# A change to a kernel

A Trainium2 kernel in raw Bass for eight cores. Each change is traced through the code before it is run; then its result is given, and at the end why.

## The inputs

From the reference program:

~~~python
kernel_name = 'mk_decoder_preln_d1_seqx_r4_3db0e2'
~~~

The reference program's inputs, by name, type and shape, before any split over the cores:

~~~text
x: float32 [8, 512, 512]
ctx_2048: float32 [8, 64, 512]
itok_BxS_0_1023: int32 [8, 512]
L0_attn_wq: float32 [512, 512]
L0_attn_wk: float32 [512, 256]
L0_attn_wv: float32 [512, 256]
L0_attn_wo: float32 [512, 512]
L0_xattn_W_kvc: float32 [512, 128]
L0_xattn_W_dq: float32 [512, 192]
L0_xattn_W_uq: float32 [192, 2048]
L0_xattn_W_qr: float32 [192, 1024]
L0_xattn_W_uk: float32 [128, 2048]
L0_xattn_W_kr: float32 [128, 64]
L0_xattn_W_uv: float32 [128, 2048]
L0_xattn_W_o: float32 [2048, 512]
L0_ffn_w_gate: float32 [2048, 512]
L0_ffn_w_up: float32 [2048, 512]
L0_ffn_w_down: float32 [512, 2048]
~~~

## The kernel

This version passes the check below. Parts that the changes do not touch are left out, as marked.

~~~python
from contextlib import ExitStack
import concourse.bass as bass
from concourse import mybir
P = 128
F32 = mybir.dt.float32
F32R = mybir.dt.float32r
BF16 = mybir.dt.bfloat16
F8 = mybir.dt.float8e4
I32 = mybir.dt.int32
ALU = mybir.AluOpType
ACT = mybir.ActivationFunctionType
AX = mybir.AxisListType
NCORES = 8
S, D = 512, 512
NT, KC = S // P, D // P
# ... lines 16 to 18 left out
LATENT = (slice(0, P), slice(P, QC))
F = 2048
FC, FG = F // P, F // 512
EPS = 1e-5
NEG = -1e30
MAGIC = 12582912.0
SELF_SCALE = float(HD) ** -0.5
X_SCALE = float(P + R) ** -0.5
C512 = float(D) ** -0.5
C2048 = float(F) ** -0.5
STACKED = 6 * 16
MAX_JOBS = [(4 * (n // 8) + 2 * (n % 2), n % 8 // 2, 2 + 2 * (n % 3)) for n in range(32)]
BESIDE = [("values", 0, 0), ("values", 0, 1), ("values", 1, 0), ("values", 1, 1),
          ("keys", 0, 0, 0), ("keys", 0, 0, 1), ("keys", 0, 1, 0), ("keys", 0, 1, 1),
          ("keys", 1, 0, 0), ("keys", 1, 0, 1), ("keys", 1, 1, 0), ("keys", 1, 1, 1),
          ("vT", 0, 0), ("vT", 0, 1), ("vT", 1, 0), ("vT", 1, 1),
          ("values", 2, 0), ("values", 2, 1), ("values", 3, 0), ("values", 3, 1),
          ("warm", 0), ("none",), ("outputs", 0), ("warm", 1), ("outputs", 1), ("warm", 0), ("warm", 0),
          ("outputs", 2), ("warm", 1), ("outputs", 3), ("warm", 0), ("warm", 0)]
OUTPUTS_AT = [2, 6, 10, 14]
SUMS_AT = [3, 7, 11]
SIGNS_AT = [23, 26, 29]
MAXIMA_AT = 2
WEIGHED = [6, 0, 6, 0]
TOTAL_BANK = [7, 0, 5]
FRONT_BANK = [7, 6, 0, 7]
GATE_BANK = [1, 3, 1, 3]
UP_BANK = [2, 4, 2, 4]
# ... lines 47 to 52 stand in the diff
in_iota in_seg in_wo in_wdq in_wqr0 in_wqr1 in_rope_x in_had in_ffn0 in_ffn1 in_ffn2 in_ffn3 stack0a stack0b stack1a stack1b stack2a stack2b rows_in store
const_ones xq_hi xq_lo wq_hi wq_lo wq_lo2 kd_zero ident_b mv rstd xn xt_ps xt proj v_ps vw rope_m rope_c rope_h rope_l
kv_ps kv kr_ps kr kd kT_ps kT vT_ps vT ak_ps ak ak_twice vo_ps vo
signs magic wabs wtot_ps wtot scaled gated ternary downed
smax_ps smax nms nmt_ps nmt st_ps probs low_sum high_sum pv den at wo_ps x1
dq_ps qc qc_lo wqr_hi wqr_lo ak_hi ak_lo vp_hi vp_lo xr_ps xcs sc_ps masked centred xexp xden xprob pt_ps ptx ptx_lo xo_ps x2 maskt ks_ones
had_ps fsc gdiag fround fint fintT_ps fintT gate_ps up_ps sg silu hid
xt_lo had2_ps hcopy pair halves across f2sc f2round f2int
f2round_tail f2int_tail f2intT_ps f2intT f2intT_tail down_ps y dve_step pool_step
""".split()
def block_kernel(nc, x, seg, ctxT, wq, wk, wv, wo, wkvc, wdq, wuqT, wqr, wuk, wkr2, wkrs2, wuv, wox,
                 gateT, upT, downT, had, rope_self, rope_cross, krope, iota, ident, out):
    ctx = ExitStack()
    with ctx:
        base, end = 16512, 229344
        at_byte = [base]
        def room(size):
            start = at_byte[0]
            at_byte[0] += (size + 31) // 32 * 32
            assert at_byte[0] <= end, at_byte[0] - end
            return start
        def place(name, shape, dt, offset=None):
            size = {F32: 4, F32R: 4, I32: 4, BF16: 2, F8: 1}[dt]
# ... lines 76 to 79 left out
        wq_sb = place("wq_sb", [P, KC, D], F32, A_W)
        wk_sb = place("wk_sb", [P, KC, G * HD], F32, A_W + 8192)
        wv_sb = place("wv_sb", [P, KC, G * HD], F32, A_W + 12288)
        wo_sb = place("wo_sb", [P, KC, D], F32, A_W)
        wqr1 = place("wqr1", [P, H * R], F32, A_W + 12288)
        A_ROT = room(16384)
        rot = place("rot", [P, 4, S], F32, A_ROT)
        parts = place("parts", [P, 4, S], F32R, A_ROT + 8192)
        had_sb = place("had_sb", [P, KC, D], F32R, A_ROT)
        down_w = place("down_w", [P, FC, D], F8, A_ROT + 8192)
# ... lines 90 to 98 left out
        xcur = place("xcur", [P, NT, D], F32)
# ... lines 100 to 113 left out
        f2s = place("f2s", [P, NT, 8], F32)
# ... lines 115 to 120 left out
        A_Q, A_K, A_V, A_P, A_XT, A_XN = (room(n) for n in (32768, 16384, 4096, 16384, 8192, 4096))
# ... lines 122 to 142 left out
        wq_hi = place("wq_hi", [P, KC, D], F32R, A_ST + 16384)
        wq_lo = place("wq_lo", [P, KC, D], F32R, A_ST + 24576)
        aT = place("aT", [P, KC, S], F32, A_XT)
        xn = place("xn", [P, 2, D], F32, A_XN)
        rows = place("rows", [H, S], F32R, A_XN)
        rcp = place("rcp", [P, S], F32, A_XN + 2048)
        vp = place("vp", [P, HP, D], F32, A_VP)
# ... lines 150 to 156 left out
        wox_sb = [place(f"wox_sb{n}", [P, 2, D], F32, at) for n, at in enumerate(
# ... lines 158 to 174 left out
        vp_hi = place("vp_hi", [P, HP, D], F32R, A_P)
        vp_lo = place("vp_lo", [P, HP, D], F32R, A_VP)
        ropex_sb = place("ropex_sb", [P, 2, S], F32, A_K + 8192)
        xT3 = place("xT3", [P, KC, P], F32R, A_K + 12288)
        fv = place("fv", [P, D], F32, A_K + 14336)
        xT3_lo = place("xT3_lo", [P, KC, P], F32R, A_V)
        fq = place("fq", [P, D], BF16, A_V + 2048)
        gdiag = place("gdiag", [P, P], F32, A_V + 3072)
        gsc = place("gsc", [P, 2, P], F32, A_W + 8192)
        fqT = place("fqT", [P, 2, KC, P], BF16, A_W + 9216)
        sg = place("sg", [P, 2, 512], F32, A_Q + 8192)
        sgate = place("sgate", [P, 2, 512], F32, A_Q + 12288)
        hid = [place(f"hid{n}", [P, FC, P], F32, (A_P, A_K)[n]) for n in range(2)]
        hx = [place(f"hx{n}", [P, FC, P], F32, (A_P + 8192, A_Q + 16384)[n]) for n in range(2)]
        hy = [place(f"hy{n}", [P, FC, P], F32, (A_ST, A_XT)[n]) for n in range(2)]
        fv2 = place("fv2", [P, F], F32, A_Q)
        f2q = place("f2q", [P, 2, F], BF16, A_VP)
        f2qT = place("f2qT", [P, FC, P], BF16, A_Q + 28672)
        ps = ctx.enter_context(nc.psum_tensor("ps", [P, 8, 512], F32))
        sems = {n: ctx.enter_context(nc.semaphore(n)) for n in SEMAPHORES}
        ternary_w = (gate_w, up_w, down_w)
        block = ctx.enter_context(nc.Block())
        def integers_ready(t, half):
            if t < NT - 1 or half:
                return "f2int", 2 * t + half + 1 if t < NT - 1 else 2 * t + 1
            return "f2int_tail", 1
        def transposed_ready(t, half):
# ... lines 202 to 207 stand in the diff
        def _(sp):
            def load(name, *pairs):
                for dst, src in pairs:
                    sp.dma_start(dst, src).then_inc(sems[name], 16)
            def load_ffn(n, quarters=range(4)):
                w = (gateT, upT, downT)[n].rearrange("(c p) n -> p c n", p=P)
                to = wst[:, :].rearrange("p (c n) -> p c n", n=w.shape[2])
                for quarter in quarters:
                    if n == 1:
                        sp.wait_ge(sems["gated"], quarter + 1)
                    elif n == 2:
                        sp.wait_ge(sems["ternary"], quarter + 1)
                    c = slice(w.shape[1] // 4 * quarter, w.shape[1] // 4 * (quarter + 1))
                    load(f"in_ffn{quarter}", (to[:, c, :], w[:, c, :]))
            def load_wox(p):
                load(f"in_wox{p}", (wox_sb[p][:, :, :],
                                    wox[2 * P * p:2 * P * (p + 1), :].rearrange("(u p) n -> p u n", p=P)))
            def stack(j, half, done):
                dst = ks[:, 4 * half:4 * half + 4, :] if j == 0 else qs[:, G * (j - 1) + 4 * half:G * (j - 1) + 4 * half + 4, :]
                src = slice(64 * half, 64 * half + 64)
                kinds = (0, 0, 1) if j == 0 else (0, 1, 0)
                for kind in range(2):
                    sp.wait_ge(sems["rope_l" if kind else "rope_h"], 2 * j + 2)
                    for c in range(3):
                        if kinds[c] != kind:
                            continue
                        for odd in range(2):
                            r0 = 32 * c + 16 * odd
                            sp.dma_start(dst[r0:r0 + 16, :, :].bitcast(F32),
                                         parts_of[j][src, 2 * kind + odd, :].bitcast(F32)).then_inc(sems[done], 16)
            load("in_ident", (ident_f[:, :], ident))
            for t in range(NT):
                load(f"x_in{t}", (xcur[:, t, :], x[t * P:(t + 1) * P, :]))
# ... lines 241 to 262 left out
            sp.wait_ge(sems["kT_ps"], 2)
            load_wox(0)
            load_wox(1)
            sp.wait_ge(sems["vT_ps"], 2)
            load_wox(2)
            load_wox(3)
            sp.wait_ge(sems["ak_ps"], 4)
            load_ffn(0, (0,))
            sp.wait_ge(sems["rope_m"], 12)
            load_wox(4)
            sp.wait_ge(sems["v_ps"], NT)
            load_wox(5)
            load_ffn(0, (1,))
            sp.wait_ge(sems["stack2a"], STACKED)
            sp.wait_ge(sems["stack2b"], STACKED)
            load_ffn(0, (2,))
            load_wox(6)
            load_wox(7)
            load_ffn(0, (3,))
            load("in_wo", (wo_sb[:, :, :], wo.rearrange("(c p) n -> p c n", p=P)))
            sp.wait_ge(sems["vo_ps"], 5)
            sp.wait_ge(sems["ak"], 4)
            sp.dma_start(ak1[QC - P:P, :], ak1[0:QC - P, :]).then_inc(sems["ak_twice"], 16)
            load("in_wdq", (wdq_sb[:, :, :].rearrange("p c n -> p (c n)"), wdq))
            sp.wait_ge(sems["vo_ps"], HP)
            load("in_wqr0", (wqr0[:, :], wqr[0:P, :]))
            load_ffn(1, (0, 1, 2))
            sp.wait_ge(sems["pv"], 4 * KC)
            sp.wait_ge(sems["den"], KC)
            load("in_wqr1", (wqr1[:, :], wqr[P:2 * P, :]))
            load_ffn(1, (3,))
            sp.wait_ge(sems["st_ps"], 2 * H)
# ... lines 295 to 303 stand in the diff
            def take(*banks):
                need = {}
                for b in banks:
                    if b in reader:
                        name, k = reader[b]
                        need[name] = max(need.get(name, k), k)
                for name, k in need.items():
                    pe.wait_ge(sems[name], k)
            def transposes_of_xn(n, b):
                pe.wait_ge(sems["xn"], n + 1)
                take(b)
                for c in range(KC):
                    mm = pe.transpose(ps[:, b, c * P:(c + 1) * P], xn[:, n % 2, c * P:(c + 1) * P], ident_f[:, :])
                mm.then_inc(sems["xt_ps"], 1)
                reader[b] = ("xt", n + 1) if n < 8 else ("xt_lo", n - 7)
            def warm_up(count, b):
                take(b)
                for _ in range(count):
                    pe.matmul(ps[:, b, 0:P], ones[:, :], ones[:, :], start=True, stop=True)
            def project_keys(odd, half):
                pe.wait_ge(sems["xt"], 2 * half + 2)
                pe.wait_ge(sems["in_wk"], 16)
                q = slice(256 * half, 256 * half + 256)
# ... lines 327 to 329 left out
                if half:
                    mm.then_inc(sems["proj"], 1)
                    reader[2 + odd] = ("rope_m", 4)
            def project(j, odds=(0, 1)):
                pe.wait_ge(sems["xq_lo"], 2)
                pe.wait_ge(sems["wq_lo" if j == 1 else "wq_lo2"], 1)
                for odd in odds:
                    b = 2 + 2 * j + odd
                    take(b)
                    cols = slice((2 * j - 2 + odd) * P, (2 * j - 1 + odd) * P)
                    for c in range(KC):
                        mm = three_products(ps[:, b, :], wq_hi[:, c, cols], wq_lo[:, c, cols], xq_hi[:, c, :], xq_lo[:, c, :],
                                            c == 0, c == KC - 1)
                    mm.then_inc(sems["proj"], 1)
                    reader[b] = ("rope_m", 4 * j + 4)
            def latent_context():
# ... lines 346 to 349 left out
                reader[7] = ("kv", 1)
            def rotary_keys():
# ... lines 352 to 355 left out
                reader[1] = ("kr", 1)
            def by_heads(w, name, half, b, heads=range(8)):
                if 0 in heads:
                    pe.wait_ge(sems["in_wuk" if name == "kT" else "in_wuv"], 16)
                    take(b)
                for u in heads:
                    mm = pe.matmul(ps[:, b, u * LK:(u + 1) * LK], w[:, 8 * half + u, :], kvT[:, :], start=True, stop=True)
                if 7 in heads:
                    mm.then_inc(sems[name + "_ps"], 1)
                    reader[b] = (name, half + 1)
            def keys_of_latent_queries(half, m, heads):
                if heads == 0:
                    pe.wait_ge(sems[f"in_wuqT{half}"], 16)
                    pe.wait_ge(sems["kT"], half + 1)
                    take(m)
# ... lines 371 to 374 left out
                if heads:
                    mm.then_inc(sems["ak_ps"], 1)
                    reader[m] = ("ak", 2 * half + m + 1)
            def values_to_outputs(p, b):
# ... lines 379 to 381 left out
                take(b)
# ... lines 383 to 386 left out
                reader[b] = ("vo", p + 1)
            def sum_weights(n):
                pe.wait_ge(sems["wabs"], 4 * n + 4)
                b = TOTAL_BANK[n]
                take(b)
                pe.matmul(ps[:, b, 0:4], ones[:, :], wabs[:, n, :], start=True, stop=True).then_inc(sems["wtot_ps"], 1)
                reader[b] = ("wtot", n + 1)
            def values(t, chunks=range(KC)):
                b = t % 2
                if 0 in chunks:
                    pe.wait_ge(sems["in_wv"], 16)
                    take(b)
# ... lines 399 to 401 left out
                if KC - 1 in chunks:
                    mm.then_inc(sems["v_ps"], 1)
                    reader[b] = ("vw", t + 1)
            def scores_for_max(n):
                h, t, b0 = MAX_JOBS[n]
                take(b0, b0 + 1)
                for u in range(2):
                    mm = pe.matmul(ps[:, b0 + u, :], qs[0:96, h + u, t * P:(t + 1) * P], ks[0:96, h // 2, :],
                                   start=True, stop=True)
                    reader[b0 + u] = ("smax", n + 1)
                mm.then_inc(sems["smax_ps"], 1)
            def maxima_to_rows(hg):
                pe.wait_ge(sems["nms"], hg + 1)
                take(0)
# ... lines 416 to 418 left out
                reader[0] = ("nmt", hg + 1)
            def scores(j):
                pair, kt, b0 = 2 * (j // 8) + j % 2, j % 8 // 2, 2 + 2 * (j % 2)
                take(b0, b0 + 1)
                for u in range(2):
                    mm = pe.matmul(ps[:, b0 + u, :], ks[0:98, pair, kt * P:(kt + 1) * P], qs[0:98, 2 * pair + u, :],
                                   start=True, stop=True)
                    reader[b0 + u] = ("probs", j + 1)
                mm.then_inc(sems["st_ps"], 1)
            def weigh(c, kt):
                b = WEIGHED[c]
                if kt == 0:
                    take(b)
# ... lines 432 to 438 left out
                reader[b] = ("at", c + 1)
            def denominators(c, part=0, parts=1):
                b = WEIGHED[c] + 1
                if part == 0:
                    take(b)
                    pe.wait_ge(sems["low_sum"], 2 * c + (2 if parts == 1 else 1))
                    pe.wait_ge(sems["high_sum"], 2 * c + (2 if parts == 1 else 1))
                for strip in range(4):
                    cols = slice(512 * (strip % 2), 512 * (strip % 2) + 512)
                    p = pt[(8 * c + 2 * part + 2 + strip // 2) % 8][:, cols] if part else psum[:, strip // 2, cols]
                    mm = pe.matmul(ps[HD * strip:HD * (strip + 1), b, :], ones[:, 0:HD], p, start=part == 0,
                                   stop=part == parts - 1, tile_position=(0, HD * strip))
                if part == parts - 1:
                    mm.then_inc(sems["den"], 1)
                    reader[b] = ("at", c + 1)
            def project_out(t, chunks):
                take(t + 2)
# ... lines 456 to 458 left out
                if KC - 1 in chunks:
                    mm.then_inc(sems["wo_ps"], 1)
                    reader[t + 2] = ("x1", t + 1)
                else:
                    reader.pop(t + 2, None)
            def latent_queries(half):
                take(6, 7)
                for i in range(2):
                    t = 2 * half + i
                    pe.wait_ge(sems["xt"], 4 + t + 1)
                    for m in range(2):
# ... lines 470 to 472 left out
                        if i:
                            mm.then_inc(sems["dq_ps"], 1)
                            reader[6 + m] = ("qc_lo", 2 * half + m + 1)
# ... lines 476 to 479 left out
            def latent_products(to, pairs, stop=False):
                for n, (a, b) in enumerate(pairs):
                    mm = pe.matmul(to, a, b, start=n == 0, stop=stop and n == len(pairs) - 1)
                return mm
            def rope_queries(half):
# ... lines 485 to 487 left out
                for p in range(HP):
                    m = HP * half + p
                    b = m % 4
                    take(b)
                    q = slice(256 * half, 256 * half + 256)
                    cols = slice(p * P, (p + 1) * P)
                    mm = latent_products(ps[:, b, 0:256],
                                         ((wqr_hi[0][:, cols], qc[0][:, q]), (wqr_hi[0][:, cols], qc_lo[:, q]),
                                          (wqr_lo[0][:, cols], qc[0][:, q]), (wqr_hi[1][:, cols], qc[1][:, q]),
                                          (wqr_lo[1][:, cols], qc[1][:, q])), True)
                    mm.then_inc(sems["xr_ps"], 1)
                    reader[b] = ("xcs", m + 1)
            def cross_scores(t):
                pe.wait_ge(sems["ak_lo"], 2)
                q = slice(t * P, t * P + P)
                ql = slice((t % 2) * P, (t % 2) * P + P)
                for hb in range(2):
                    b = 4 + 2 * (t % 2) + hb
                    take(b)
                    cols = slice(512 * hb, 512 * hb + 512)
                    latent_products(ps[:, b, :],
                                    ((qc[0][:, q], ak_hi[0][:, cols]), (qc[0][:, q], ak_lo[0][:, cols]),
                                     (qc_lo[:, q], ak_hi[0][:, cols]), (qc[1][:, q], ak_hi[1][:, cols]),
                                     (qc[1][:, q], ak_lo[1][:, cols])))
# ... lines 512 to 517 left out
                    reader[b] = ("masked", t + 1)
                mm.then_inc(sems["sc_ps"], 1)
            def cross_transposes(t):
                pe.wait_ge(sems["xprob"], t + 1)
                for hb in range(2):
                    take(hb)
# ... lines 524 to 528 left out
                    reader[hb] = ("ptx_lo", 2 * t + hb + 1)
            def cross_out(t, pairs=range(HP)):
                b = 2 + t % 2
                if 0 in pairs:
                    take(b)
# ... lines 534 to 539 left out
                if HP - 1 in pairs:
                    mm.then_inc(sems["xo_ps"], 1)
                    reader[b] = ("x2", t + 1)
            def ffn_rotate(t):
                b = FRONT_BANK[t]
                take(b)
# ... lines 546 to 550 left out
                reader[b] = ("fround", t + 1)
            def ffn_integers(t):
                b = FRONT_BANK[t]
                take(b)
# ... lines 555 to 561 left out
                reader[b] = ("fintT", t + 1)
            def ffn_gate_up(t, groups):
                pe.wait_ge(sems["fintT"], t + 1)
                for g in groups:
                    for b, w, sem, user in ((GATE_BANK[g], gate_w, "gate_ps", "sg"), (UP_BANK[g], up_w, "up_ps", "hid")):
                        take(b)
# ... lines 568 to 573 left out
                        reader[b] = (user, FG * t + g + 1)
            def ffn_hidden_rotate(t, groups):
                for g in groups:
                    b = HIDDEN_BANK[g]
                    take(b)
                    pe.wait_ge(sems["hid"], FG * t + g + 1)
                    for u in range(4):
                        mm = pe.matmul(ps[:, b, u * P:(u + 1) * P], hid[t % 2][:, 4 * g + u, :],
                                       had_sb[:, 0, 0:P].bitcast(F32), start=True, stop=True)
                    mm.then_inc(sems["had2_ps"], 1)
                    reader[b] = ("pair" if g % 2 else "hcopy", 2 * t + g // 2 + 1)
            def ffn_down_transposes(t, halves):
                for half in halves:
                    b = DOWN_T_BANK[t][half]
                    take(b)
                    wait_for(pe, *integers_ready(t, half))
                    for c in range(8):
                        k = 8 * half + c
                        mm = pe.transpose(ps[:, b, :].bitcast(BF16)[:, c * P:(c + 1) * P],
                                          f2q[:, t % 2, k * P:(k + 1) * P], ident_b[:, :])
                    mm.then_inc(sems["f2intT_ps"], 1)
                    reader[b] = transposed_ready(t, half)
# ... lines 596 to 609 stand in the diff
            for t in range(NT):
                transposes_of_xn(t, t % 2)
                if t < 2:
                    warm_up(2, 7)
                if t == 2:
                    project_keys(0, 0)
            project_keys(1, 0)
            for odd in range(2):
                project_keys(odd, 1)
            project(1)
            latent_context()
            project(2, (0,))
            rotary_keys()
            project(2, (1,))
            for half in range(2):
                by_heads(wuk_sb, "kT", half, half)
            warm_up(10, 6)
            pe.wait_ge(sems["stack0a"], STACKED)
            pe.wait_ge(sems["stack1a"], STACKED)
            for n in range(32):
                if n == 8:
                    pe.wait_ge(sems["stack1b"], STACKED)
# ... lines 632 to 706 left out
            cross_out(2)
            pe.wait_ge(sems["in_had"], 16)
            ffn_rotate(0)
            transposes_of_xn(9, FRONT_BANK[1])
            cross_out(3, range(4))
            pe.wait_ge(sems["ident_b"], 1)
            ffn_integers(0)
            ffn_rotate(1)
            cross_out(3, range(4, HP))
            pe.wait_ge(sems["gated"], 4)
            pe.wait_ge(sems["ternary"], 4)
            for n in range(FG * NT + 2):
                t, g = divmod(n, FG)
                if t < NT:
                    ffn_gate_up(t, (g,))
                if n >= 2:
                    ffn_hidden_rotate((n - 2) // FG, ((n - 2) % FG,))
                if g == (2 if t else 1) and t + 1 < NT:
                    ffn_integers(t + 1)
                if g == 1 and t + 2 < NT:
                    transposes_of_xn(8 + t + 2, FRONT_BANK[t + 2])
                if g == 3 and t + 2 < NT:
# ... lines 729 to 735 stand in the diff
            warm_up(8, HIDDEN_BANK[2])
            ffn_down_transposes(2, (0, 1))
            ffn_down(2)
            ffn_down_transposes(3, (0, 1))
            ffn_down(3)
        @block.scalar
        def _(act):
            def copy_out(name, k, to, b, cols=512):
                act.wait_ge(sems[name + "_ps"], k)
                act.copy(to, ps[0:to.shape[0], b, 0:cols]).then_inc(sems[name], 1)
            def evacuate_xt(n, b, to):
                act.wait_ge(sems["xt_ps"], n + 1)
                act.copy(to, ps[:, b, :].rearrange("p (c q) -> p c q", c=KC)).then_inc(sems["xt"], 1)
            def high_parts(j):
                for odd in range(2):
                    act.wait_ge(sems["rope_c"], 2 * j + odd + 1)
                    act.copy(parts_of[j][:, odd, :], rot[:, 2 * odd, :]).then_inc(sems["rope_h"], 1)
            def signs(n, quarter):
                act.wait_ge(sems[f"in_ffn{quarter}"], 16 * (n + 1))
                cols = slice(F * quarter, F * (quarter + 1))
                w = ternary_w[n][:, :, :].rearrange("p c n -> p (c n)")[:, cols]
                act.activation(w, wst[:, cols], ACT.Sign, saturate=False).then_inc(sems["signs"], 1)
            def sums(n, quarter):
                act.wait_ge(sems["signs"], 4 * n + quarter - 3)
                cols = slice(F * quarter, F * (quarter + 1))
                act.activation(wst[:, cols], wst[:, cols], ACT.Abs, accum_out=wabs[:, n, quarter:quarter + 1]
                               ).then_inc(sems["wabs"], 1)
            def magnitudes(n, quarter):
                act.wait_ge(sems[f"in_ffn{quarter}"], 16 * (n + 1))
                cols = slice(F * quarter, F * (quarter + 1))
                w = ternary_w[n][:, :, :].rearrange("p c n -> p (c n)")[:, cols]
                act.activation(w, wst[:, cols], ACT.Abs, saturate=False, accum_out=wabs[:, n, quarter:quarter + 1]
                               ).then_inc(sems["wabs"], 1)
            def rounded_signs(n, quarter):
# ... lines 770 to 773 left out
                cols = slice(F * quarter, F * (quarter + 1))
                w = ternary_w[n][:, :, :].rearrange("p c n -> p (c n)")[:, cols]
                act.activation(w, wst[:, cols], ACT.Sign, bias=unmagic[:, :], saturate=False
# ... lines 777 to 820 left out
            def ffn_intT(t):
                act.wait_ge(sems["fintT_ps"], t + 1)
                if t > 1:
                    act.wait_ge(sems["sg"], FG * (t - 1))
                    act.wait_ge(sems["up_ps"], FG * (t - 1))
# ... lines 826 to 828 left out
            def ffn_silu(t, groups):
                for g in groups:
                    n = FG * t + g
# ... lines 832 to 835 left out
            def copy_pair(t, half):
                act.wait_ge(sems["had2_ps"], FG * t + 2 * half + 1)
# ... lines 838 to 841 left out
            def ffn_round2(t):
                act.wait_ge(sems["f2sc"], t + 1)
                for half in range(2) if t < NT - 1 else (1,):
                    cols = slice(1024 * half, 1024 * half + 1024)
                    act.activation(fv2[:, cols], hy[t % 2][:, 8 * half:8 * half + 8, :].rearrange("p u q -> p (u q)"),
                                   ACT.Copy, bias=MAGIC, scale=f2s[:, t, 2:3]).then_inc(sems["f2round"], 1)
            def ffn_integers2(t):
                for half in range(2) if t < NT - 1 else (1,):
                    cols = slice(1024 * half, 1024 * half + 1024)
# ... lines 851 to 853 left out
                    act.activation(f2q[:, t % 2, cols], fv2[:, cols], ACT.Copy, bias=-MAGIC).then_inc(sems["f2int"], 1)
            def ffn_int2T(t):
                for half in range(2) if t < NT - 1 else (1,):
                    act.wait_ge(sems["f2intT_ps"], 2 * t + half + 1)
                    if t:
                        act.wait_ge(sems["down_ps"], t)
                    act.copy(f2qT[:, 8 * half:8 * half + 8, :].rearrange("p c q -> p (c q)"),
# ... lines 861 to 863 left out
            for t in range(NT):
                q = slice(t * P, (t + 1) * P)
# ... lines 866 to 869 left out
            for half in range(2):
                cols = slice(256 * half, 256 * half + 256)
                act.copy(wq_hi[:, :, cols], wq_sb[:, :, cols]).then_inc(sems["wq_hi"], 1)
# ... lines 873 to 952 left out
            for n in range(FG * NT):
                t, g = divmod(n, FG)
# ... lines 955 to 987 left out
        def _(dve):
# ... lines 989 to 998 left out
            def ln_normalise(n, src):
# ... lines 1000 to 1002 left out
                dve.tensor_scalar(xn[:, n % 2, :], src, mv[:, n, 0:1], rstd[:, n:n + 1], ALU.subtract, ALU.mult
                                  ).then_inc(sems["xn"], 1)
            def context_keys():
                dve.wait_ge(sems["kr_ps"], 1)
                for n in range(2):
                    for v in range(2):
                        last = dve.tensor_tensor(ktmp[:, 2 * v + n, :], ps[:, 1, n * LK:(n + 1) * LK],
                                                 krope_sb[:, 2 * v + n, :], ALU.mult)
# ... lines 1011 to 1013 left out
                for v in range(2):
                    for u in range(2):
                        q = slice(64 * u, 64 * u + 64)
                        dve.tensor_tensor(kd[q, v, q], ktmp[q, 2 * v, :], ktmp[q, 2 * v + 1, :], ALU.add
                                          ).then_inc(sems["kd"], 1)
            def thresholds(n):
                dve.wait_ge(sems["wtot_ps"], n + 1)
                dve.tensor_reduce(wsum[:, n:n + 1], ps[:, TOTAL_BANK[n], 0:4], AX.X, ALU.add).then_inc(sems["wtot"], 1)
                dve.wait_ge(sems["wtot"], n + 1)
                step(dve.tensor_scalar(wsc[:, n:n + 1], wsum[:, n:n + 1], 1.0 / (F * D), EPS, ALU.mult, ALU.max))
                settle()
                if n == 1:
                    step(dve.tensor_scalar(wthr[:, n:n + 1], wsc[:, n:n + 1], 0.5, None, ALU.mult))
# ... lines 1027 to 1029 left out
            def ternary(n, quarter):
                cols = slice(F * quarter, F * (quarter + 1))
                w = ternary_w[n][:, :, :].rearrange("p c n -> p (c n)")[:, cols]
                dve.scalar_tensor_tensor(w, wst[:, cols], wthr[:, n:n + 1], w, ALU.is_gt, ALU.mult, saturate=False
                                         ).then_inc(sems["ternary"], 1)
            def scaled(n, quarter):
                cols = slice(F * quarter, F * (quarter + 1))
                dve.tensor_scalar(wst[:, cols], wst[:, cols], wthr[:, n:n + 1], MAGIC, ALU.mult, ALU.add
                                  ).then_inc(sems["scaled"], 1)
            def rotate(j):
                if j:
                    dve.wait_ge(sems["rope_l"], 2 * j)
                for v in (0, 2, 1, 3):
                    dve.wait_ge(sems["proj"], 2 * j + v % 2 + 1)
                    dve.tensor_tensor(rot[:, v, :], ps[:, 2 + 2 * j + v % 2, :], rope_sb[:, (v + v // 2) % 2, :],
                                      ALU.mult).then_inc(sems["rope_m"], 1)
            def combine(j):
                dve.wait_ge(sems["rope_m"], 4 * j + 4)
                dve.tensor_tensor(rot[:, 0, :], rot[:, 0, :], rot[:, 1, :], ALU.subtract).then_inc(sems["rope_c"], 1)
                dve.tensor_tensor(rot[:, 2, :], rot[:, 2, :], rot[:, 3, :], ALU.add).then_inc(sems["rope_c"], 1)
# ... lines 1050 to 1067 left out
            def sum_probabilities(n):
                first, second = (pt[(4 * n + m) % 8][:, :] for m in (1, 3))
                total = psum[:, 1, :]
                if n % 2:
                    dve.wait_ge(sems["probs"], 4 * n + 2)
                    dve.wait_ge(sems["high_sum"], n)
                    step(dve.tensor_tensor(total, total, first, ALU.add))
                    dve.wait_ge(sems["probs"], 4 * n + 4)
                    settle()
                    dve.tensor_tensor(total, total, second, ALU.add).then_inc(sems["high_sum"], 1)
# ... lines 1078 to 1083 left out
                dve.tensor_tensor(total, first, second, ALU.add).then_inc(sems["high_sum"], 1)
# ... lines 1085 to 1087 left out
            def normalise_heads(c):
# ... lines 1089 to 1095 left out
                dve.tensor_tensor(aT[:, c, :], ps[:, b, :], rcp[:, :], ALU.mult).then_inc(sems["at"], 1)
            def rotate_queries(half):
# ... lines 1098 to 1101 left out
                for p in range(HP):
                    m = HP * half + p
                    dve.wait_ge(sems["xr_ps"], m + 1)
                    q = slice(256 * half, 256 * half + 256)
                    dve.tensor_tensor(xc[:, p, :], ps[:, m % 4, 0:256], ropex_sb[:, 0, q], ALU.mult)
                    dve.tensor_tensor(xs[:, p, :], ps[:, m % 4, 0:256], ropex_sb[:, 1, q], ALU.mult
                                      ).then_inc(sems["xcs"], 1)
            def latent_low(half):
                for m in range(2):
                    dve.wait_ge(sems["qc"], 2 * half + m + 1)
                    q = slice(256 * half, 256 * half + 256)
                    part = slice(64 * m, P)
                    dve.tensor_tensor((qc[1] if m else qc_lo)[part, q], ps[part, 6 + m, 0:256], qc[m][part, q].bitcast(F32),
# ... lines 1115 to 1123 left out
            def mask_and_centre(t):
# ... lines 1125 to 1131 left out
                dve.tensor_tensor(e, ps[:, b0:b0 + 2, :].rearrange("p b (h k) -> p (b h) k", k=LK),
                                  maskt[:, t:t + 1, :].broadcast_to([P, H, LK]), ALU.add).then_inc(sems["masked"], 1)
# ... lines 1134 to 1138 left out
            def denominators(t):
                dve.wait_ge(sems["xexp"], t + 1)
                step(dve.tensor_reduce(xsum[:, t, :], ex[:, t % 2, :, :], AX.X, ALU.add))
                settle()
                dve.reciprocal(xrec[:, t, :], xsum[:, t, :]).then_inc(sems["xden"], 1)
            def residual2(t):
                dve.wait_ge(sems["xo_ps"], t + 1)
                dve.tensor_tensor(xcur[:, t, :], ps[:, 2 + t % 2, :], xcur[:, t, :], ALU.add).then_inc(sems["x2"], 1)
            def ffn_stats(t):
                dve.wait_ge(sems["x2"], t + 1)
                ln_stats(8 + t, xcur[:, t, :])
            def ffn_ln(t):
                ln_normalise(8 + t, xcur[:, t, :])
            def ffn_scales(t):
# ... lines 1153 to 1155 left out
                step(dve.tensor_scalar(fs[:, t, 1:2], fs[:, t, 0:1], C512, EPS, ALU.mult, ALU.max))
                settle()
                step(dve.reciprocal(fs[:, t, 4:5], fs[:, t, 1:2]))
                dve.tensor_scalar(fs[:, t, 5:6], fs[:, t, 1:2], wsc[:, 0:1], 1.0 / 127.0, ALU.mult, ALU.mult)
                step(dve.tensor_scalar(fs[:, t, 6:7], fs[:, t, 1:2], wsc[:, 1:2], C2048 / 127.0, ALU.mult, ALU.mult))
                settle()
                dve.tensor_scalar(fs[:, t, 2:3], fs[:, t, 4:5], 127.0 * C512, None, ALU.mult).then_inc(sems["fsc"], 1)
# ... lines 1163 to 1167 left out
            def scaled_gate(t, g):
                n = FG * t + g
# ... lines 1170 to 1172 left out
                dve.tensor_tensor(sg[:, n % 2, :].rearrange("p (u q) -> p u q", u=4),
                                  ps[:, GATE_BANK[g], :].rearrange("p (u q) -> p u q", u=4),
                                  gsc[:, t % 2:t % 2 + 1, :].broadcast_to([P, 4, P]), ALU.mult).then_inc(sems["sg"], 1)
            def hidden(t, g):
                n = FG * t + g
                dve.wait_ge(sems["silu"], n + 1)
                dve.wait_ge(sems["up_ps"], n + 1)
                if t > 1 and g == 0:
                    dve.wait_ge(sems["had2_ps"], FG * (t - 1))
                dve.tensor_tensor(hid[t % 2][:, 4 * g:4 * g + 4, :].rearrange("p u q -> p (u q)"), sgate[:, n % 2, :],
                                  ps[:, UP_BANK[g], :], ALU.mult).then_inc(sems["hid"], 1)
            def pair(t, half):
                dve.wait_ge(sems["hcopy"], 2 * t + half + 1)
                dve.wait_ge(sems["had2_ps"], FG * t + 2 * half + 2)
                a, b = (hx[t % 2][:, 8 * half + n:8 * half + n + 4, :].rearrange("p u q -> p (u q)") for n in (0, 4))
                bank = ps[:, HIDDEN_BANK[2 * half + 1], :]
                step(dve.tensor_tensor(b, a, bank, ALU.subtract))
                dve.tensor_tensor(a, a, bank, ALU.add).then_inc(sems["pair"], 1)
            def high_half(t):
                dve.wait_ge(sems["pair"], 2 * t + 2)
                dve.wait_ge(sems["f2round"], 2 * t - 2)
                for level in range(2):
                    settle()
                    src, dst = (hx[t % 2], hy[t % 2]) if level == 0 else (hy[t % 2], hx[t % 2])
                    a, b = (w[:, FC // 2:FC, :].rearrange("p (r u m) q -> p r u (m q)", u=2, m=1 << level)
                            for w in (src, dst))
                    step(dve.tensor_tensor(b[:, :, 0, :], a[:, :, 0, :], a[:, :, 1, :], ALU.add))
                    step(dve.tensor_tensor(b[:, :, 1, :], a[:, :, 0, :], a[:, :, 1, :], ALU.subtract))
            def sums_across(t):
# ... lines 1202 to 1204 left out
                step(dve.tensor_tensor(hy[t % 2][:, 0:8, :], a, b, ALU.add))
# ... lines 1206 to 1208 left out
            def ffn_maximum2(t, half):
# ... lines 1210 to 1212 left out
                step(dve.tensor_reduce(f2s[:, t, 6 * half:6 * half + 1],
                                       hy[t % 2][:, 8 * half:8 * half + 8, :].rearrange("p u q -> p (u q)"), AX.X, ALU.max,
                                       apply_absolute_value=True))
            def ffn_scales2(t):
                settle()
                step(dve.tensor_scalar(f2s[:, t, 7:8], f2s[:, t, 0:1], f2s[:, t, 6:7], fs[:, t, 6:7], ALU.max, ALU.mult))
                settle()
                step(dve.tensor_scalar(f2s[:, t, 1:2], f2s[:, t, 7:8], EPS, None, ALU.max))
                settle()
                step(dve.reciprocal(f2s[:, t, 4:5], f2s[:, t, 1:2]))
                step(dve.tensor_scalar(f2s[:, t, 5:6], f2s[:, t, 1:2], wsc[:, 2:3], 1.0 / 127.0, ALU.mult, ALU.mult))
                settle()
                dve.tensor_scalar(f2s[:, t, 2:3], f2s[:, t, 4:5], fs[:, t, 6:7], 127.0, ALU.mult, ALU.mult
                                  ).then_inc(sems["f2sc"], 1)
            def ffn_integers2(t):
                dve.wait_ge(sems["f2int"], 2 * t - 1)
                dve.wait_ge(sems["f2sc"], t + 1)
                dve.tensor_scalar(fv2[:, 0:1024], hy[t % 2][:, 0:8, :].rearrange("p u q -> p (u q)"), f2s[:, t, 2:3], MAGIC,
                                  ALU.mult, ALU.add).then_inc(sems["f2round_tail"], 1)
                dve.wait_ge(sems["f2round_tail"], 1)
                dve.wait_ge(sems["f2intT_ps"], 2 * t - 2)
                dve.tensor_scalar(f2q[:, t % 2, 0:1024], fv2[:, 0:1024], MAGIC, None, ALU.subtract
                                  ).then_inc(sems["f2int_tail"], 1)
            def ffn_int2T(t):
                dve.wait_ge(sems["f2intT_ps"], 2 * t + 1)
                dve.wait_ge(sems["down_ps"], t)
# ... lines 1239 to 1247 stand in the diff
                if t:
                    ln_normalise(t - 1, xcur[:, t - 1, :])
            ln_normalise(NT - 1, xcur[:, NT - 1, :])
            for half in range(2):
                q = slice(256 * half, 256 * half + 256)
                dve.wait_ge(sems["xq_hi"], 2 * half + 2)
                dve.tensor_tensor(xq_lo[:, :, q], xT[:, :, q], xq_hi[:, :, q].bitcast(F32), ALU.subtract
                                  ).then_inc(sems["xq_lo"], 1)
            dve.wait_ge(sems["wq_hi"], 1)
            dve.tensor_tensor(wq_lo[:, :, 0:256], wq_sb[:, :, 0:256], wq_hi[:, :, 0:256].bitcast(F32), ALU.subtract
                              ).then_inc(sems["wq_lo"], 1)
            dve.wait_ge(sems["in_rope"], 16)
            rotate(0)
            combine(0)
            low_parts(0)
            rotate(1)
            combine(1)
            low_parts(1)
            context_keys()
            rotate(2)
            combine(2)
            low_parts(2)
# ... lines 1270 to 1274 left out
                if n == 4:
                    thresholds(0)
                    scaled(0, 0)
                if n and n % 2 == 0:
                    normalise_heads(n // 2 - 1)
                sum_probabilities(n)
                if n < 4:
                    copy_outputs(4 + n)
                else:
                    scaled(0, n - 3)
            normalise_heads(KC - 1)
            for t in range(NT):
                dve.wait_ge(sems["wo_ps"], t + 1)
                dve.tensor_tensor(xcur[:, t, :], ps[:, t + 2, :], xcur[:, t, :], ALU.add).then_inc(sems["x1"], 1)
                dve.wait_ge(sems["x1"], t + 1)
                ln_stats(4 + t, xcur[:, t, :])
                if t:
                    ln_normalise(4 + t - 1, xcur[:, t - 1, :])
            ln_normalise(7, xcur[:, 3, :])
            latent_low(0)
            rotate_queries(0)
            latent_low(1)
            thresholds(1)
# ... lines 1298 to 1306 stand in the diff
            cross_low(0)
            mask_and_centre(2)
            cross_low(1)
            mask_and_centre(3)
            denominators(2)
            denominators(3)
            residual2(0)
            ffn_stats(0)
            cross_low(2)
            ffn_ln(0)
            residual2(1)
            ffn_stats(1)
            cross_low(3)
            ffn_ln(1)
            ffn_xt_low(0)
            thresholds(2)
            scaled(2, 0)
            scaled(2, 1)
            residual2(2)
            ffn_stats(2)
            ffn_scales(0)
            ffn_xt_low(1)
            ffn_ln(2)
# ... lines 1330 to 1334 left out
            for n in range(FG * NT):
                t, g = divmod(n, FG)
                scaled_gate(t, g)
                if n:
                    hidden((n - 1) // FG, (n - 1) % FG)
                if g == 0:
                    if t == 0:
                        ffn_ln(3)
                    elif t < NT - 1:
                        ffn_scales(t + 1)
                    if t >= 2:
                        ffn_maximum2(t - 2, 0)
                elif g == 1:
                    if t:
                        pair(t - 1, 1)
                    if t >= 2:
                        ffn_maximum2(t - 2, 1)
                        ffn_scales2(t - 2)
                elif g == 2:
                    if t + 2 < NT:
                        ffn_xt_low(t + 2)
                else:
                    if t:
                        sums_across(t - 1)
                        differences_across(t - 1)
# ... lines 1360 to 1369 stand in the diff
            ffn_maximum2(NT - 1, 0)
            ffn_maximum2(NT - 1, 1)
            ffn_scales2(NT - 1)
            ffn_integers2(NT - 1)
            ffn_out(1)
            ffn_int2T(NT - 1)
            ffn_out(2)
            ffn_out(3)
        @block.gpsimd
        def _(pool):
            steps = [0]
            def step(ins):
                steps[0] += 1
                ins.then_inc(sems["pool_step"], 1)
            def settle():
                pool.wait_ge(sems["pool_step"], steps[0])
            def rsqrt(n):
                pool.wait_ge(sems["mv"], n + 1)
                step(pool.tensor_scalar(vare[:, n:n + 1], mv[:, n, 1:2], EPS, None, ALU.add))
                settle()
                pool.tensor_tensor(rstd[:, n:n + 1], vare[:, n:n + 1], mhalf[:, :], ALU.pow).then_inc(sems["rstd"], 1)
            pool.memset(ones[:, :], 1.0).then_inc(sems["const_ones"], 1)
# ... lines 1392 to 1403 left out
            step(pool.tensor_scalar(seg_8[:, :], seg_f[:, :], -8.0, None, ALU.add))
            settle()
            for t in range(NT):
                pool.tensor_scalar(maskt[:, t, :], iota_sb[:, :], seg_f[:, t:t + 1], NEG, ALU.is_gt, ALU.mult)
                step(pool.tensor_scalar(mask_lo[:, :], iota_sb[:, :], seg_8[:, t:t + 1], NEG, ALU.is_lt, ALU.mult))
                settle()
                last = pool.tensor_tensor(maskt[:, t, :], maskt[:, t, :], mask_lo[:, :], ALU.add)
# ... lines 1411 to 1417 left out
            def sum_probabilities(n):
                first, second = (pt[(4 * n + m) % 8][:, :] for m in (0, 2))
                total = psum[:, 0, :]
                if n % 2:
                    pool.wait_ge(sems["probs"], 4 * n + 1)
                    pool.wait_ge(sems["low_sum"], n)
                    step(pool.tensor_tensor(total, total, first, ALU.add))
                    pool.wait_ge(sems["probs"], 4 * n + 3)
                    settle()
                    pool.tensor_tensor(total, total, second, ALU.add).then_inc(sems["low_sum"], 1)
# ... lines 1428 to 1433 left out
                pool.tensor_tensor(total, first, second, ALU.add).then_inc(sems["low_sum"], 1)
            def rows_of_maxima(hg):
                pool.wait_ge(sems["nmt"], hg + 1)
                for part in range(2):
                    pool.dma_start(qs[96 + part:97 + part, 8 * hg:8 * hg + 8, :].bitcast(F32),
                                   rows[8 * part:8 * part + 8, :].bitcast(F32)).then_inc(sems["rows_in"], 16)
# ... lines 1440 to 1461 left out
            def normalise(t):
                pool.wait_ge(sems["xden"], t + 1)
                e = ex[:, t % 2, :, :]
                pool.tensor_tensor(e, e, xrec[:, t, :].unsqueeze(2).broadcast_to([P, H, LK]), ALU.mult
# ... lines 1466 to 1471 left out
            def butterfly(t, half):
                pool.wait_ge(sems["pair"], 2 * t + half + 1)
# ... lines 1474 to 1477 left out
                for level in range(2):
# ... lines 1479 to 1481 left out
                    step(pool.tensor_tensor(b[:, :, 0, :], a[:, :, 0, :], a[:, :, 1, :], ALU.add))
# ... lines 1483 to 1492 left out
def _tables(np):
    f = np.float32
    had = np.array([[1.0]], f)
    while had.shape[0] < D:
# ... lines 1497 to 1509 left out
def kernel(x, ctx_2048, itok_BxS_0_1023, L0_attn_wq, L0_attn_wk, L0_attn_wv, L0_attn_wo, L0_xattn_W_kvc,
# ... lines 1511 to 1524 left out
    shared = dict(
        wq=a(L0_attn_wq).reshape(D, 2, 2, 4, HD // 2, 2).transpose(0, 1, 5, 2, 4, 3).reshape(D, D),
        wk=by_rows(a(L0_attn_wk).reshape(D, 2, 4, HD // 2, 2).transpose(0, 4, 1, 3, 2).reshape(D, G * HD)),
# ... lines 1528 to 1541 left out
    out = nc.dram_tensor("out_0", (S, D), F32, kind="ExternalOutput").ap()
# ... lines 1543 to 1545 left out
~~~

## The check

Each version is built for the chip and then run in the instruction-level simulator with its race detector on. The run must end, and the outputs must be finite and agree with the reference within bounds. A version can fail by a data race, a semaphore race, a deadlock, NaN or inf, wrong values, a read of memory that it has not written, or a refusal by the build. The simulator fills memory that was never written with NaN and refuses most reads of bytes that still belong to an earlier tile. The race detector takes semaphore waits and drains, with what follows from them, as order. Queue order serves between TensorE's matmuls and transposes, except in the row-tile case below; on another engine it does not order a compute instruction's write after an earlier compute instruction's read, whatever the distance. It also counts as data races, when nothing orders them, two engines on one PSUM bank and 32-partition quadrant, reads included; two matmuls from different row tiles of one tiling mode into one bank and quadrant; and two Pool instructions in which different Q7 cores both read or both write the same 16 partitions, the cores being counted from each operand's start partition. A wait on an engine's compute instruction covers its earlier compute instructions. Most reads of SBUF or PSUM bytes last written under another tensor's name are refused, padding included.

## Change 1, to the kernel above

~~~diff
--- before.py
+++ after.py
@@ -47,6 +47,7 @@
 HIDDEN_BANK = [5, 6, 5, 6]
 DOWN_T_BANK = [[0, 7], [1, 3], [2, 4], [5, 6]]
 DOWN_BANK = [0, 7, 0, 7]
+LAST_BANK = 1
 SEMAPHORES = """
 x_in0 x_in1 x_in2 x_in3 in_ident in_ctx in_wk in_wq in_wv in_rope in_wuk in_wuqT0 in_wuqT1 in_wuv in_wox0 in_wox1 in_wox2 in_wox3
 in_wox4 in_wox5 in_wox6 in_wox7
@@ -202,6 +203,8 @@
             if t < NT - 1 or half:
                 return "f2intT", 2 * t + half + 1 if t < NT - 1 else 2 * t + 1
             return "f2intT_tail", 1
+        def output_parts(t):
+            return (slice(0, D // 2), slice(D // 2, D)) if t == NT - 1 else (slice(0, D),)
         def wait_for(engine, name, count):
             engine.wait_ge(sems[name], count)
         @block.sync
@@ -295,9 +298,10 @@
             load("in_rope_x", (ropex_sb[:, :, :], rope_cross))
             load_ffn(2)
             for t in range(NT):
-                sp.wait_ge(sems["y"], t + 1)
-                sp.dma_start(out[t * P:(t + 1) * P, :], xcur[:, t, :]).then_inc(sems["store"], 16)
-            sp.wait_ge(sems["store"], 16 * NT)
+                for part, cols in enumerate(output_parts(t)):
+                    sp.wait_ge(sems["y"], t + part + 1)
+                    sp.dma_start(out[t * P:(t + 1) * P, cols], xcur[:, t, cols]).then_inc(sems["store"], 16)
+            sp.wait_ge(sems["store"], 16 * (NT + 1))
         @block.tensor
         def _(pe):
             reader = {}
@@ -596,14 +600,18 @@
             def ffn_down(t):
                 if t == 0:
                     pe.wait_ge(sems["downed"], 4)
-                take(DOWN_BANK[t])
-                for half in range(2):
-                    wait_for(pe, *transposed_ready(t, half))
-                    for c in range(8):
-                        k = 8 * half + c
-                        mm = pe.matmul(ps[:, DOWN_BANK[t], :], f2qT[:, k, :], down_w[:, k, :], start=k == 0, stop=k == FC - 1)
-                mm.then_inc(sems["down_ps"], 1)
-                reader[DOWN_BANK[t]] = ("y", t + 1)
+                for part, cols in enumerate(output_parts(t)):
+                    b = LAST_BANK if part else DOWN_BANK[t]
+                    take(b)
+                    for half in range(2):
+                        if cols.start == 0:
+                            wait_for(pe, *transposed_ready(t, half))
+                        for c in range(8):
+                            k = 8 * half + c
+                            mm = pe.matmul(ps[:, b, cols], f2qT[:, k, :], down_w[:, k, cols], start=k == 0,
+                                           stop=k == FC - 1)
+                    mm.then_inc(sems["down_ps"], 1)
+                    reader[b] = ("y", t + part + 1)
             pe.wait_ge(sems["const_ones"], 1)
             warm_up(12, 7)
             pe.wait_ge(sems["in_ident"], 16)
@@ -729,7 +737,7 @@
                     ffn_rotate(t + 2)
                 if t == NT - 1 and g == 0:
                     ffn_down_transposes(0, (0, 1))
-                if t == NT - 1 and g == 2:
+                if n == FG * NT:
                     ffn_down(0)
             ffn_down_transposes(1, (0, 1))
             ffn_down(1)
@@ -1239,9 +1247,11 @@
                 dve.tensor_copy(f2qT[:, 0:8, :].rearrange("p c q -> p (c q)"), ps[:, DOWN_T_BANK[t][0], :].bitcast(BF16)
                                 ).then_inc(sems["f2intT_tail"], 1)
             def ffn_out(t):
-                dve.wait_ge(sems["down_ps"], t + 1)
-                dve.scalar_tensor_tensor(xcur[:, t, :], ps[:, DOWN_BANK[t], :], f2s[:, t, 5:6], xcur[:, t, :],
-                                         ALU.mult, ALU.add).then_inc(sems["y"], 1)
+                for part, cols in enumerate(output_parts(t)):
+                    dve.wait_ge(sems["down_ps"], t + part + 1)
+                    b = LAST_BANK if part else DOWN_BANK[t]
+                    dve.scalar_tensor_tensor(xcur[:, t, cols], ps[:, b, cols], f2s[:, t, 5:6], xcur[:, t, cols],
+                                             ALU.mult, ALU.add).then_inc(sems["y"], 1)
             for t in range(NT):
                 dve.wait_ge(sems[f"x_in{t}"], 16)
                 ln_stats(t, xcur[:, t, :])
@@ -1298,9 +1308,9 @@
             for quarter in range(2):
                 ternary(1, quarter)
             mask_and_centre(0)
-            ternary(1, 2)
             rotate_queries(1)
             denominators(0)
+            ternary(1, 2)
             mask_and_centre(1)
             denominators(1)
             ternary(1, 3)
@@ -1360,10 +1370,10 @@
                     pair(t, 0)
             hidden(NT - 1, FG - 1)
             ffn_maximum2(2, 0)
-            ffn_out(0)
-            pair(NT - 1, 1)
             ffn_maximum2(2, 1)
             ffn_scales2(2)
+            pair(NT - 1, 1)
+            ffn_out(0)
             high_half(NT - 1)
             sums_across(NT - 1)
             differences_across(NT - 1)
~~~

### Trace

1. The hunks, in order.
 - `LAST_BANK = 1`: a new constant naming a PSUM bank.
 - `output_parts(t)`: column slices 0:256 and 256:512 for t = 3, and 0:512 for the other tiles.
 - SP store loop: five waits on `y`, five DMAs, and a last wait on `store` for 16*(NT+1).
 - `ffn_down`: one pass per part, in bank `DOWN_BANK[t]` or `LAST_BANK`, with increments of `down_ps` and `reader[b]` naming `y`.
 - PE loop: `ffn_down(0)` moves from n = 14 to n = 16.
 - `ffn_out`: one instruction per part, waiting on `down_ps` and incrementing `y`.
 - DVE: `ternary(1, 2)` moves after `rotate_queries(1)` and `denominators(0)`.
 - DVE tail: `ffn_maximum2(2, 1)` and `ffn_scales2(2)` now precede `pair(3, 1)`, and `ffn_out(0)` follows it.

2. Counts. PE increments `down_ps` to 1, 2, 3 for t = 0, 1, 2, then 4 and 5 for the parts of t = 3. `dve.wait_ge(sems["down_ps"], t + part + 1)` asks 1, 2, 3, 4, 5. DVE increments `y` five times and SP asks 1, 2, 3, 4, 5. Only PE increments `down_ps`, in matmul order, and only DVE increments `y`, from its FIFO. `store` receives five times 16 = 80, and 16*(4+1) = 80. That wait takes the whole total, so no partial completion can meet it. The older waits, `down_ps >= t` for t = 3 in both versions of `ffn_int2T`, still mean that tile 2 is done.

3. Bank 1 for part 1. Who reads bank 1 last? `GATE_BANK[2]` left reader ("sg", 15). `ffn_down_transposes(1, ...)` took it and set `transposed_ready(1, 0)` = ("f2intT", 3). `take(1)` in `ffn_down(3)` waits for f2intT >= 3, the ACT copy out of bank 1. `warm_up(8, HIDDEN_BANK[2])` is in bank 5, transposes(2) in banks 2 and 4, transposes(3) in 5 and 6, and down(2) in bank 0. Nobody else is in bank 1.

4. Does DVE collide with PE in the split? `ffn_out(3)` part 0 reads bank 7 while PE may write bank 1. These are different banks, which the Trainium skill's PSUM page allows. Part 1 reads bank 1 only after down_ps 5, and PE has nothing after that. Each part starts its own group with `start=k == 0`, one group per bank, so the bit clearing of one does not touch the other.

5. Operands of part 1. `if cols.start == 0` skips the wait for `f2qT` in part 1. Part 0 of the same tile has cols.start 0 and made both waits on the same queue, and nothing rewrites `f2qT` after tile 3. Tiles 0 to 2 have start 0 as well, so their waits stay. Output [128, 256], moving [128, 256] of `down_w` and stationary `f2qT[:, k, :]` keep the old dtypes and fit one bank.

6. Stores. The DMA of `xcur[:, 3, 0:256]` may run while DVE writes `xcur[:, 3, 256:512]`. The bytes are disjoint, in SBUF and in `out`. The second DMA waits for y 5. All 512 columns are stored.

7. `ffn_down(0)` at n = 16. The loop is `range(FG * NT + 2)`, n = 0 to 17, so n = 16 occurs once, with t = 4, g = 0. That trip does hidden_rotate(3, 2), then `ffn_down(0)`. n = 17 does hidden_rotate(3, 3), the sixteenth `had2_ps`. `ffn_down_transposes(0)` at n = 12 still precedes. The call waits for downed 4, `take(0)` waits for f2intT 1, then the call waits for f2intT 1 and 2, all of which PE already required at n = 14.
 Could ACT block on the later down_ps 1 while PE needs ACT? `ffn_int2T(1)` waits for f2intT_ps 3 first. That comes from transposes(1), issued after the loop, so in a version that ran to its end ACT cannot have placed it before anything that PE needs up to n = 17. No cycle.

8. DVE tail. `pair(3, 1)` waits for hcopy 8 and had2_ps 16. hidden_rotate(3, 3) needs hid 16, made by `hidden(NT - 1, FG - 1)` ahead of the tail, and bank 6 free through ("pair", 7), which is `pair(3, 0)` at DVE n = 15. PE reaches n = 17 without any `y`. `ffn_out(0)` then waits for down_ps 1, incremented at n = 16. PE's first need of y 1 is `take(0)` in `ffn_down(2)`, and y 2 comes from `ffn_out(1)`, after `ffn_integers2(3)`. PE's transposes(1) and down(1) in bank 7 need f2int and f2intT from ACT, not `y`. No cycle.

9. Is `ffn_maximum2(2, 1)` early for its data? It reads `hy[0][:, 8:16]`. `differences_across(2)` was issued at n = 15, before the tail, and `ffn_maximum2(2, 0)` already stood ahead of `pair(3, 1)`. The waits of `ffn_maximum2` are left out; its `step` on `f2s` and the `settle()` opening `ffn_scales2` remain adjacent. `pair(3, 1)` touches `hx[1]`, not `hy[0]`, so no write changes sides.

10. f2sc 3 formerly also implied down_ps 1 and pair 8. Does ACT lean on either? ACT's `ffn_round2(2)` waits for f2sc 3. In the old order f2sc 3 came after `ffn_out(0)`, which needed down(0), which needed ACT's own `ffn_int2T(0)` copies. Hence ACT must issue `ffn_int2T(0)` before `ffn_round2(2)`, or the old version would have hung. That copy waits for f2intT_ps 2, so overwriting `f2q[:, 0]` after PE read it is ordered even though 851 to 853 are left out. In the same way hcopy 8 was needed for the old f2sc 3, so `copy_pair(3, 1)` precedes `ffn_round2(2)` on ACT and the new order adds no blockage. `f2qT` for tile 1 is guarded by the explicit `down_ps` wait.

11. `high_half(3)` still waits for pair 8 and f2round 4, the two rounds each of tiles 0 and 1, so `hy[1]` is free of ACT. `ffn_out(0)` between them touches only `xcur[:, 0, :]`, bank 0 and `f2s[:, 0, 5:6]`, all old. PE's rewrite of bank 0 waits for y 1.

12. `ternary(1, 2)` later. The increments remain in quarter order 0, 1, 2, 3. It reads `wst` quarter 2, and SP overwrites that quarter only after `ternary` 3. Its readiness comes from waits before quarters 0 and 1 in the same stream, and moving later keeps those waits ahead of it. PE wants ternary 4 much later, and `ternary(1, 3)` has not moved.

13. Can that delay close a cycle? Ternary 3 now needs xr_ps of half 1 and xexp 1. SP's load of quarter 2 for n = 2 waits on it, and SP has only quarter 3 and the stores behind it. The cycle would need ACT to read in_ffn2 for n = 2 before its first exponential, or before a copy that `rope_queries(1)` needs. ACT's order in 873 to 952 is left out. Quarter 3 already waited behind `denominators(1)`, and PE's `rope_queries` depends on `qc` and `wqr` parts, none named by `ternary`. The printed lines give no cycle; the point stays slightly open.

14. Weighing. The riskiest new access is part 1's write to bank 1, closed by `take(b)` with ("f2intT", 3) and by the DVE wait for down_ps 5. Semaphore totals agree, the tail reorder has no cycle, and its lost transitive order is restored by ACT's own stream. The one residue is ACT's hidden order around `ternary` 3, which could only show as a deadlock. The forecast is a pass.

Verdict before the run: it passes the check (chance of passing: 88 in 100).

### Result

The version passed the check. It also gave the right result on a Trainium2 chip.

## Why change 1 passed

A near version failed with a data race:

~~~text
PsumBankConflict: PSUM bank conflict (core 0): DVE READ(ps) and the earlier PE WRITE(ps) both use PSUM bank 7, partitions 0-31, and nothing orders them: the earlier instruction is PE instruction #1614 and engine DVE is only synchronized with PE instructions through #1598.
Prior Instruction I-2373 :  PE Matmult out=[dt.float32@ps_set+3840:[[4096, 128], [1, 256]]] in=[dt.float8e4@down_w_57_set+7936:[[8192, 128], [1, 256]], dt.bfloat16@f2qT_175_set+1920:[[2048, 128], [1, 128]]] start_tensor_calc=False stop_tensor_calc=True tile_size=(128, 128) tile_position=(0, 0)  update:S[down_ps]++1
[cut]
~~~

From that version to this one:

~~~diff
--- before.py
+++ after.py
@@ -48,4 +48,5 @@
 DOWN_T_BANK = [[0, 7], [1, 3], [2, 4], [5, 6]]
 DOWN_BANK = [0, 7, 0, 7]
+LAST_BANK = 1
 SEMAPHORES = """
 x_in0 x_in1 x_in2 x_in3 in_ident in_ctx in_wk in_wq in_wv in_rope in_wuk in_wuqT0 in_wuqT1 in_wuv in_wox0 in_wox1 in_wox2 in_wox3
@@ -600,6 +601,7 @@
                 if t == 0:
                     pe.wait_ge(sems["downed"], 4)
-                take(DOWN_BANK[t])
-                for cols in output_parts(t):
+                for part, cols in enumerate(output_parts(t)):
+                    b = LAST_BANK if part else DOWN_BANK[t]
+                    take(b)
                     for half in range(2):
                         if cols.start == 0:
@@ -607,8 +609,8 @@
                         for c in range(8):
                             k = 8 * half + c
-                            mm = pe.matmul(ps[:, DOWN_BANK[t], cols], f2qT[:, k, :], down_w[:, k, cols], start=k == 0,
+                            mm = pe.matmul(ps[:, b, cols], f2qT[:, k, :], down_w[:, k, cols], start=k == 0,
                                            stop=k == FC - 1)
                     mm.then_inc(sems["down_ps"], 1)
-                reader[DOWN_BANK[t]] = ("y", t + 1)
+                    reader[b] = ("y", t + part + 1)
             pe.wait_ge(sems["const_ones"], 1)
             warm_up(12, 7)
@@ -1248,5 +1250,6 @@
                 for part, cols in enumerate(output_parts(t)):
                     dve.wait_ge(sems["down_ps"], t + part + 1)
-                    dve.scalar_tensor_tensor(xcur[:, t, cols], ps[:, DOWN_BANK[t], cols], f2s[:, t, 5:6], xcur[:, t, cols],
+                    b = LAST_BANK if part else DOWN_BANK[t]
+                    dve.scalar_tensor_tensor(xcur[:, t, cols], ps[:, b, cols], f2s[:, t, 5:6], xcur[:, t, cols],
                                              ALU.mult, ALU.add).then_inc(sems["y"], 1)
             for t in range(NT):
~~~

Tile 3's output is now made in two column halves, and DVE evacuates the first after `down_ps` 4 while PE may still be running the second. Two engines on one PSUM bank and quadrant conflict even at disjoint columns; the Trainium skill's PSUM page, the stated check and the message agree on this.

What keeps it right is `b = LAST_BANK if part else DOWN_BANK[t]`, in both `ffn_down` and `ffn_out`: part 0 uses bank 7 and part 1 uses bank 1. Bank 1 is free because `take(b)` waits for `f2intT` 3, the copy of tile 1's first transposes. DVE reads it only after `down_ps` 5.

The near version wrote both halves to `DOWN_BANK[3]` = 7. Its message fits exactly. Output offset 3840 = 7*512 + 256, `down_w` offset 7936 = 15*512 + 256, and `f2qT` offset 1920 = 15*128, so the write is part 1, k = 15. DVE was synchronized through #1598, which is 16 instructions before #1614: the last matmul of part 0. The reader is part 0 of `ffn_out(3)`, which waits for `down_ps` 4 only; part 1 waits for `down_ps` 5, which would have synchronized DVE with #1614. Moving part 1 to bank 1 removes the shared bank, with no added wait between that read and those matmuls.

The trace in hindsight. Steps 3 and 4 decided it: bank 1's last user is closed by `f2intT` 3, and DVE's part 0 read of bank 7 no longer meets PE's part 1 writes. Step 13 left ACT's order around `ternary` 3 open because those lines are left out; the completed run settles that no deadlock follows. Step 9 rested on the unprinted waits of `ffn_maximum2`, step 10 on inference from the earlier passing order, and step 12 on unprinted waits before quarters 0 and 1. The simulator pass covers these three for its race check. The chip run gave the right result but does not by itself prove each order.

To carry over. When one matmul output is split so that a reader drains the first part while PE computes the next, check that the parts lie in different PSUM banks, since disjoint columns of one bank and quadrant still conflict; then check who last used the new bank.
